# First raw-Bass version of group norm plus shifted-window attention with residual: a hand-semaphored five-engine pipeline with a two-bank PSUM ring and split fp16 operands

A Trainium2 kernel in raw Bass, reviewed for correctness before it was run.

## The reference

~~~python
import numpy as np
import jax
import jax.numpy as jnp
def _softmax(x, axis=-1):
    return jax.nn.softmax(x, axis=axis)
def _gelu(x):
    return jax.nn.gelu(x, approximate=True)
def _silu(x):
    return jax.nn.silu(x)
def _sigmoid(x):
    return jax.nn.sigmoid(x)
def _layernorm(x, axis=-1, eps=1e-5):
    m = jnp.mean(x, axis=axis, keepdims=True)
    v = jnp.var(x, axis=axis, keepdims=True)
    return (x - m) / jnp.sqrt(v + eps)
def _scatter_add(tgt, idx, src, axis=0):
    return tgt.at[idx].add(src)
def _segment_sum(src, seg, n):
    return jax.ops.segment_sum(src, seg, n)
kernel_name = 'mk_conv_preact_d1_conv_nhwc64_b6db6b'
def setup_inputs(seed: int = 0):
    np.random.seed(seed)
    _w = jnp.asarray
    def _rec_inputs():
        import jax
        import jax.numpy as jnp
        _gk = jax.random.key(seed)
        x = 1.648e-05 + 1 * jax.random.normal(jax.random.fold_in(_gk, 1), (4, 192, 192, 64), jnp.float32)
        return x
    x = _rec_inputs()
    def _L0_conv_setup():
        import jax, jax.numpy as jnp
        import numpy as np
        WS = (8, 8)
        HEADS = 8
        DH = 64
        SHIFT = (4, 4)
        SCALE = DH ** (-0.5)
        key = jax.random.key(seed)
        ks = jax.random.split(key, 5)
        dim = 64
        inner = HEADS * DH
        b, h, w = (4, 192, 192)
        x = jax.random.normal(ks[0], (b, h, w, dim), dtype=jnp.float32)
        Wq = jax.random.normal(ks[1], (dim, inner), dtype=jnp.float32) * dim ** (-0.5)
        Wkv = jax.random.normal(ks[2], (dim, 2 * inner), dtype=jnp.float32) * dim ** (-0.5)
        Wo = jax.random.normal(ks[3], (inner, dim), dtype=jnp.float32) * inner ** (-0.5)
        bo = jnp.zeros((dim,), dtype=jnp.float32)
        seq_l = WS[0] * WS[1]
        pos_emb = jax.random.normal(ks[4], (1, HEADS, seq_l, seq_l), dtype=jnp.float32)
        return {'x': x, 'Wq': Wq, 'Wkv': Wkv, 'Wo': Wo, 'bo': bo, 'pos_emb': pos_emb}
    _L0_conv_all = _L0_conv_setup()
    _L0_conv_in = {k: v for k, v in _L0_conv_all.items() if k in ('Wq', 'Wkv', 'Wo', 'bo', 'pos_emb', )}
    del _L0_conv_all
    return {
        "x": x,
        "L0_conv_Wq": _L0_conv_in["Wq"],
        "L0_conv_Wkv": _L0_conv_in["Wkv"],
        "L0_conv_Wo": _L0_conv_in["Wo"],
        "L0_conv_bo": _L0_conv_in["bo"],
        "L0_conv_pos_emb": _L0_conv_in["pos_emb"],
    }
def reference(x, L0_conv_Wq, L0_conv_Wkv, L0_conv_Wo, L0_conv_bo, L0_conv_pos_emb):
    import jax
    import jax.numpy as jnp
    def _L0_conv_ref(x, Wq, Wkv, Wo, bo, pos_emb):
        import jax, jax.numpy as jnp
        import numpy as np
        WS = (8, 8)
        HEADS = 8
        DH = 64
        SHIFT = (4, 4)
        SCALE = DH ** (-0.5)
        b, h, w, c = x.shape
        L = WS[0] * WS[1]
        if SHIFT[0] > 0:
            x = jnp.roll(x, shift=(-SHIFT[0], -SHIFT[1]), axis=(1, 2))
        nw = b * (h // WS[0]) * (w // WS[1])
        x_inp = x.reshape(nw, L, c)
        q = x_inp @ Wq
        kv = x_inp @ Wkv
        k, v = jnp.split(kv, 2, axis=-1)
        q = q.reshape(nw, HEADS, L, DH) * SCALE
        k = k.reshape(nw, HEADS, L, DH)
        v = v.reshape(nw, HEADS, L, DH)
        sim = jnp.einsum('bhid,bhjd->bhij', q, k) + pos_emb
        attn = jax.nn.softmax(sim, axis=-1)
        out = jnp.einsum('bhij,bhjd->bhid', attn, v)
        out = out.reshape(nw, L, HEADS * DH)
        out = out @ Wo + bo
        out = out.reshape(b, h, w, c)
        if SHIFT[0] > 0:
            out = jnp.roll(out, shift=(SHIFT[0], SHIFT[1]), axis=(1, 2))
        return out
    def _gn(v, G=32, eps=1e-5):
        B_, H_, W_, C_ = v.shape
        g = v.reshape(B_, H_, W_, G, C_ // G)
        m = jnp.mean(g, axis=(1, 2, 4), keepdims=True)
        s = jnp.var(g, axis=(1, 2, 4), keepdims=True)
        return ((g - m) / jnp.sqrt(s + eps)).reshape(v.shape)
    def _ln_c(v, eps=1e-6):
        m = jnp.mean(v, axis=-1, keepdims=True)
        s = jnp.var(v, axis=-1, keepdims=True)
        return (v - m) / jnp.sqrt(s + eps)
    def _ln_t(v, eps=1e-5):
        m = jnp.mean(v, axis=-1, keepdims=True)
        s = jnp.var(v, axis=-1, keepdims=True)
        return (v - m) / jnp.sqrt(s + eps)
    def _to_tokens(v):
        B_, H_, W_, C_ = v.shape
        return v.reshape(B_, H_ * W_, C_)
    def _from_tokens(t, like):
        return t.reshape(like.shape)
    x = x + _L0_conv_ref(_gn(x), L0_conv_Wq, L0_conv_Wkv, L0_conv_Wo, L0_conv_bo, L0_conv_pos_emb)
    return x
_drawn_inputs = setup_inputs
def setup_inputs(seed=0):
    import zlib
    import numpy as np
    out = dict(_drawn_inputs(seed))
    spreads = {'L0_conv_bo': (0.0, 0.1)}
    factors = {}
    for name, (base, spread) in spreads.items():
        noise = np.random.default_rng([zlib.crc32(name.encode()), seed]).standard_normal(out[name].shape)
        drawn = base * np.exp(spread * noise) if base else spread * noise
        out[name] = jnp.asarray(drawn.astype(out[name].dtype))
    for name, factor in factors.items():
        out[name] = (out[name] * factor).astype(out[name].dtype)
    return out
~~~

## The kernel

A first version; none has passed the check yet.

The kernel computes x plus windowed attention of the group-normalised x in one launch. A prologue gathers per-group statistics. A software pipeline of 576 slots then handles two windows of two image sets each, with the next step's projections interleaved into the current step's softmax and matmuls. The data operands of the projections and the attention are split into fp16 high and low parts so that matmuls keep near-fp32 accuracy. All ordering comes from counting semaphores whose targets are closed formulas of the slot number T, so one loop body serves the steady state.

~~~python
import concourse.bass as bass
from concourse import mybir
from contextlib import ExitStack
F32 = mybir.dt.float32
F16 = mybir.dt.float16
ALU = mybir.AluOpType
ACT = mybir.ActivationFunctionType
AX = mybir.AxisListType
P = 128
C = 64
HEADS = 8
DH = 64
L = 64
INNER = HEADS * DH
SLICES = 8
GROUPS = 32
SHIFT = 4
GN_EPS = 1e-5
W_UP = 8.0
WO_UP = 16.0
P_UP = 64.0
SIM_UP = W_UP * W_UP / DH ** -0.5
OUT_DOWN = 1.0 / (P_UP * WO_UP)
TILES = 3
WIN = 2
SETS = 2
STEP_TOK = TILES * WIN * L
U = WIN * HEADS
PROJ = 22
XT = 2
def build(nc, x, wq, wkv, wo, bo, pos, out):
    B, H, W, _ = x.shape
    STEPS = H
    SLOTS = TILES * STEPS
    NIT = STEPS // 2
    IMG_TOK = H * W
    PTOK = IMG_TOK // P
    CHUNK = min(96, PTOK)
    CHUNKS = PTOK // CHUNK
    NCH = B * CHUNKS
    xrow = x.rearrange("b h w c -> (b h) w c")
    orow = out.rearrange("b h w c -> (b h) w c")
    xflat = x.rearrange("b h w c -> b (h w) c")
    v_dram = nc.dram_tensor("v_parts", (2 * TILES * WIN, 4, L, INNER), F16, kind="Internal").ap()
    def ring_before(T):
        n = XT + PROJ + XT
        full = min(T, SLOTS)
        steps, part = full // TILES, full % TILES
        n += PROJ * min(steps, STEPS - 1) + XT * min(steps, STEPS - 2)
        if steps + 1 < STEPS:
            n += [0, 8, 16][part]
        return n + max(0, T - 2)
    def parts_before(T):
        full = min(T, SLOTS)
        steps, part = full // TILES, full % TILES
        return PROJ + PROJ * min(steps, STEPS - 1) + ([0, 8, 16][part] if steps + 1 < STEPS else 0)
    class Slot:
        def __init__(self, it, u):
            self.it, self.u = it, u
            self.number = 6 * it + u if isinstance(it, int) else None
            self.tile = u % TILES
            self.step_parity = (u // TILES) % 2
        def at(self, f):
            if self.number is not None:
                return f(self.number)
            one, two = f(6 + self.u), f(12 + self.u)
            return self.it * (two - one) + (2 * one - two)
        def has(self, f):
            return f(self.number) if self.number is not None else f(6 + self.u)
        def step(self, ahead=0):
            return self.at(lambda T: T // TILES + ahead)
    def wait(eng, sem, slot, f):
        v = slot.at(f)
        if not isinstance(v, int) or v > 0:
            eng.wait_ge(sem, v)
    def slots(eng, run):
        for u in range(6):
            run(Slot(0, u))
        with eng.Fori(1, NIT - 1) as it:
            for u in range(6):
                run(Slot(it, u))
        for u in range(8):
            run(Slot(NIT - 1, u))
    def ring_list(tt):
        if tt == 0:
            return [("q", s) for s in range(8)]
        if tt == 1:
            return [("v", i) for i in range(6)] + [("k", 0), ("k", 1)]
        return [("k", s) for s in range(2, 8)]
    in_slots = lambda T: T < SLOTS
    has_next = lambda T: T // TILES + 1 < STEPS and T < SLOTS
    has_next2 = lambda T: T // TILES + 2 < STEPS and T < SLOTS
    ctx = ExitStack()
    with ctx:
        def sb(name, shape, dt):
            return ctx.enter_context(nc.sbuf_tensor(name, shape, dt))
        def pb(name, shape, dt):
            return ctx.enter_context(nc.psum_tensor(name, shape, dt))
        def sem(name):
            return ctx.enter_context(nc.semaphore(name))
        ident = sb("ident", [P, P], F32)
        ident16 = sb("ident16", [P, P], F16)
        ident_up = sb("ident_up", [P, P], F16)
        w_qkv = sb("w_qkv", [P, 2, 3 * INNER], F16)
        w_out = sb("w_out", [P, 2, SLICES, P], F16)
        pos_sb = sb("pos_sb", [P, 2, HEADS * L], F16)
        bo_sb = sb("bo_sb", [P, C], F32)
        gn_tab = sb("gn_tab", [P, 2, STEPS, SETS], F32)
        x_in = sb("x_in", [P, 2, TILES * WIN, C], F32)
        x_res = sb("x_res", [P, 2, TILES * WIN, C], F32)
        x_dup = sb("x_dup", [P, TILES * WIN, 2, C], F32)
        xn = sb("xn", [P, SETS, STEP_TOK], F32)
        xs = sb("xs", [P, SETS, STEP_TOK], F16)
        q_sb = sb("q_sb", [P, TILES, 2, U * L], F16)
        k_sb = sb("k_sb", [P, 2, 2, TILES * U * L], F16)
        v_sb = sb("v_sb", [P, TILES, 4, INNER], F16)
        q_bd = sb("q_bd", [P, TILES, 2 * U, P], F16)
        v_bd = sb("v_bd", [P, TILES, 4 * HEADS, P], F16)
        e_in = sb("e_in", [P, WIN, HEADS, L], F32)
        pe_f = sb("pe_f", [P, WIN, HEADS, L], F32)
        pn_f = sb("pn_f", [P, WIN, HEADS, L], F32)
        row_max = sb("row_max", [P, WIN, HEADS], F32)
        row_sum = sb("row_sum", [P, WIN, HEADS], F32)
        row_sum_s = sb("row_sum_s", [P, WIN, HEADS], F32)
        row_inv = sb("row_inv", [P, WIN, HEADS], F32)
        p_hi = sb("p_hi", [P, 2, HEADS, WIN * L], F16)
        p_lo = sb("p_lo", [P, 2, HEADS, WIN * L], F16)
        pt_hi = sb("pt_hi", [P, HEADS, SETS * L], F16)
        pt_lo = sb("pt_lo", [P, HEADS, SETS * L], F16)
        o_hi = sb("o_hi", [P, SLICES, SETS, L], F16)
        o_lo = sb("o_lo", [P, SLICES, SETS, L], F16)
        y_sb = sb("y_sb", [P, 2, TILES * WIN, C], F32)
        ring = [pb(f"ring{i}", [P, 512], F32) for i in range(2)]
        s_ps = [pb(f"s_ps{i}", [P, HEADS, L], F32) for i in range(WIN)]
        pt_ps = [pb(f"pt_ps{i}", [P, HEADS, P], F16) for i in range(2)]
        o_ps = [pb(f"o_ps{i}", [P, SETS, HEADS // 2, L], F32) for i in range(2)]
        w_loaded = sem("w_loaded")
        stat_loaded = [sem(f"stat_loaded{i}") for i in range(2)]
        stat_used = sem("stat_used")
        consts_made = sem("consts_made")
        ident_made = sem("ident_made")
        bd_cleared = sem("bd_cleared")
        w_hi_made = sem("w_hi_made")
        w_made = sem("w_made")
        gn_step = sem("gn_step")
        gn_sums = sem("gn_sums")
        std_made = sem("std_made")
        gn_made = sem("gn_made")
        xin_loaded = [sem(f"xin_loaded{i}") for i in range(2)]
        xdup_made = sem("xdup_made")
        xs_hi_made = sem("xs_hi_made")
        xs_made = sem("xs_made")
        xb_made = sem("xb_made")
        ring_filled = sem("ring_filled")
        ring_free = sem("ring_free")
        hi_made = sem("hi_made")
        q_loaded = [sem(f"q_loaded{i}") for i in range(TILES)]
        v_stored = [sem(f"v_stored{i}") for i in range(TILES)]
        v_loaded = [sem(f"v_loaded{i}") for i in range(TILES)]
        s_filled = sem("s_filled")
        max_made = sem("max_made")
        sub_made = sem("sub_made")
        exp_made = sem("exp_made")
        sum_made = sem("sum_made")
        sum_scaled = sem("sum_scaled")
        inv_made = sem("inv_made")
        norm_made = sem("norm_made")
        ph_made = sem("ph_made")
        pl_made = sem("pl_made")
        pt_filled = sem("pt_filled")
        pth_made = sem("pth_made")
        ptl_made = sem("ptl_made")
        o_filled = sem("o_filled")
        oh_made = sem("oh_made")
        ol_made = sem("ol_made")
        y_stored = [sem(f"y_stored{i}") for i in range(2)]
        def chunk_view(t):
            flat = t[:, :, :, :].rearrange("p a s c -> p (a s c)").bitcast(F32)
            return flat[:, 0:CHUNK * C].rearrange("p (t c) -> p t c", c=C)
        stat_x = [chunk_view(q_bd), chunk_view(v_bd)]
        w_f = sb("w_f", [P, 2 * INNER], F32)
        stats = sb("stats", [P, NCH, GROUPS, 6], F32)
        gn_pv = sb("gn_pv", [P, B, GROUPS, 2], F32)
        gn_mean = sb("gn_mean", [P, B, GROUPS, 2], F32)
        gn_var = sb("gn_var", [P, B, GROUPS, 2], F32)
        gn_dev = sb("gn_dev", [P, B, GROUPS, 2], F32)
        avg = sb("avg", [P, P], F32)
        gn_c = sb("gn_c", [P, 2, B], F32)
        gn_s = sb("gn_s", [P, B], F32)
        block = ctx.enter_context(nc.Block())
        print("SBUF left", nc.sbuf_bytes_remaining)
        def row_views(t_dram, row, tile_view):
            both = t_dram[bass.ds(row, 2)]
            for r in range(2):
                yield tile_view[:, 2 * r:2 * r + 2, :], both[r, SHIFT:SHIFT + 2 * L, :].rearrange(
                    "(w t) c -> t w c", w=2)
            n = L - SHIFT
            yield tile_view[0:n, 4:6, :], both[:, SHIFT + 2 * L:W, :].rearrange("r t c -> t r c")
            yield tile_view[n:L, 4:6, :], both[:, 0:SHIFT, :].rearrange("r t c -> t r c")
        ROW_DMAS = 4 * SETS * 16
        def move_step(eng, dram, buf, parity, step, semaphore, store):
            for st in range(SETS):
                row = step * 2 + st * 2 * H
                for chip, mem in row_views(dram, row, buf[st * L:(st + 1) * L, parity]):
                    if store:
                        eng.dma_start(mem, chip).then_inc(semaphore, 16)
                    else:
                        eng.dma_start(chip, mem).then_inc(semaphore, 16)
        @block.sync
        def _(sp):
            def load(dst, src):
                sp.dma_start(dst, src).then_inc(w_loaded, 16)
            for half in range(2):
                rows = slice(half * C, (half + 1) * C)
                load(w_f[rows, 0:INNER], wq)
            for half in range(2):
                load(pn_f[half * L:(half + 1) * L, 0], pos.rearrange("a h i j -> i (a h) j"))
                load(pe_f[half * L:(half + 1) * L, 0], wo.rearrange("(s d) c -> d s c", d=DH))
            load(bo_sb[:, :], bo.partition_broadcast(P))
            for ch in range(NCH):
                if ch >= 2:
                    sp.wait_ge(stat_used, ch - 1)
                im, part = ch // CHUNKS, ch % CHUNKS
                src = xflat[im].rearrange("(p t) c -> p t c", p=P)[:, part * CHUNK:(part + 1) * CHUNK, :]
                sp.dma_start(stat_x[ch % 2], src).then_inc(stat_loaded[ch % 2], 16)
                if ch == 1:
                    sp.wait_ge(w_made, 1)
                    for half in range(2):
                        load(w_f[half * C:(half + 1) * C, :], wkv)
            for n in range(2):
                move_step(sp, xrow, x_in, n, n, xin_loaded[n], False)
            sp.wait_ge(bd_cleared, 1)
            def q_blocks(tile):
                src = q_sb[:, tile].rearrange("p a (u i) -> p (a u) i", i=L)
                for st in range(SETS):
                    r = slice(st * DH, (st + 1) * DH)
                    sp.dma_start(q_bd[r, tile, :, r], src[r]).then_inc(q_loaded[tile], 16)
            def v_store(parity, tile):
                for w in range(WIN):
                    dst = v_dram[(parity * TILES + tile) * WIN + w].rearrange("a t n -> t a n")
                    sp.dma_start(dst, v_sb[w * L:(w + 1) * L, tile]).then_inc(v_stored[tile], 16)
            def v_blocks(parity, tile):
                for w in range(WIN):
                    r = slice(w * DH, (w + 1) * DH)
                    src = v_dram[(parity * TILES + tile) * WIN + w].rearrange(
                        "a (h t) (s d) -> (t s) (a h) d", h=HEADS, s=SLICES)
                    sp.dma_start(v_bd[r, tile, :, r], src).then_inc(v_loaded[tile], 16)
            sp.wait_ge(ring_free, XT + 8)
            for tile in range(TILES):
                q_blocks(tile)
            for tile in range(TILES):
                sp.wait_ge(ring_free, XT + 8 + 2 * (tile + 1))
                v_store(0, tile)
            sp.wait_ge(v_stored[0], 32)
            v_blocks(0, 0)
            def slot(s):
                tt, par = s.tile, s.step_parity
                nxt = 1 - par
                if tt == 0:
                    if s.has(has_next2):
                        wait(sp, xb_made, s, lambda T: T // TILES + 1)
                        wait(sp, xdup_made, s, lambda T: T // TILES + 1)
                        move_step(sp, xrow, x_in, par, s.step(2), xin_loaded[par], False)
                    if s.has(in_slots):
                        wait(sp, v_stored[1], s, lambda T: 32 * (T // TILES + 1))
                        wait(sp, o_filled, s, lambda T: 2 * (T - TILES + 2))
                        v_blocks(par, 1)
                    if s.has(has_next):
                        wait(sp, ring_free, s, lambda T: ring_before(T) + min(1, max(0, T - 1)) + 8)
                        wait(sp, s_filled, s, lambda T: 2 * (T + 1))
                        q_blocks(0)
                if tt == 1:
                    if s.has(in_slots):
                        wait(sp, v_stored[2], s, lambda T: 32 * (T // TILES + 1))
                        wait(sp, o_filled, s, lambda T: 2 * (T - TILES + 1))
                        v_blocks(par, 2)
                    if s.has(has_next):
                        wait(sp, s_filled, s, lambda T: 2 * (T + 1))
                        q_blocks(1)
                        for tile in range(TILES):
                            wait(sp, v_loaded[tile], s, lambda T: 32 * (T // TILES))
                            wait(sp, ring_free, s, lambda T: ring_before(T) + (T >= 2) + 2 * (tile + 1))
                            v_store(nxt, tile)
                    if s.has(lambda T: T >= 4):
                        wait(sp, ring_free, s, lambda T: ring_before(T) + 1)
                        move_step(sp, orow, y_sb, nxt, s.step(-1), y_stored[nxt], True)
                if tt == 2 and s.has(in_slots):
                    if s.has(has_next):
                        wait(sp, v_stored[0], s, lambda T: 32 * (T // TILES + 2))
                        wait(sp, o_filled, s, lambda T: 2 * (T - 1))
                        v_blocks(nxt, 0)
                        wait(sp, s_filled, s, lambda T: 2 * (T + 1))
                        q_blocks(2)
            slots(sp, slot)
            for parity in range(2):
                sp.wait_ge(y_stored[parity], ROW_DMAS * NIT)
        def hi_view(kind, n, par):
            return part_view(kind, n, par, 0)
        def part_view(kind, n, par, part):
            if kind == "q":
                return q_sb[:, :, part, :].rearrange("p a (u s) -> p a u s", s=SLICES)[:, :, :, n]
            if kind == "k":
                return k_sb[:, par, part, :].rearrange("p (u s) -> p u s", s=SLICES)[:, :, n]
            return v_sb[:, n // 2, 2 * part + n % 2, :]
        def o_view(t, hf, st):
            return t[:, :, st, hf * (L // 2):(hf + 1) * (L // 2)]
        def o_src(hf, st):
            return o_ps[hf][:, st, :, :].rearrange("p h (t s) -> p s (h t)", s=SLICES)
        @block.gpsimd
        def _(pool):
            pool.memset(ident[:, :], 0.0).then_inc(ident_made, 1)
            pool.wait_ge(ident_made, 1)
            pool.affine_select(out=ident[:, :], in_=ident[:, :], compare_op=ALU.not_equal, fill=1.0,
                               base=0, pattern=[[-1, P]], channel_multiplier=1).then_inc(ident_made, 1)
            pool.memset(avg[:, :], 1.0 / P).then_inc(consts_made, 1)
            pool.memset(w_out[:, :, :, :].rearrange("p a s c -> p (a s c)"), 0.0).then_inc(consts_made, 1)
            pool.wait_ge(stat_used, NCH)
            pool.memset(q_bd[:, :, :, :].rearrange("p a s c -> p (a s c)").bitcast(F32), 0.0)
            pool.memset(v_bd[:, :, :, :].rearrange("p a s c -> p (a s c)").bitcast(F32), 0.0).then_inc(bd_cleared, 1)
            def dup(sl, parity):
                wait(pool, xin_loaded[parity], sl, lambda T: ROW_DMAS * ((T // TILES + 2) // 2 + 1))
                wait(pool, ring_filled, sl, lambda T: ring_before(T - 1))
                pool.tensor_copy(x_dup[:, :, :, :], x_in[:, parity, :, None, :].broadcast_to(
                    [P, TILES * WIN, 2, C])).then_inc(xdup_made, 1)
            def first_dup(n):
                pool.wait_ge(xin_loaded[n], ROW_DMAS)
                if n:
                    pool.wait_ge(ring_filled, XT)
                pool.tensor_copy(x_dup[:, :, :, :], x_in[:, n, :, None, :].broadcast_to(
                    [P, TILES * WIN, 2, C])).then_inc(xdup_made, 1)
            def low_x():
                return pool.tensor_tensor(xs[C:P, :, :], xn[C:P, :, :], xs[C:P, :, :], ALU.subtract)
            def add_bias(parity):
                pool.tensor_tensor(x_res[:, parity], x_in[:, parity],
                                   bo_sb[:, None, :].broadcast_to([P, TILES * WIN, C]),
                                   ALU.add).then_inc(xb_made, 1)
            first_dup(0)
            pool.wait_ge(w_loaded, 7 * 16)
            add_bias(0)
            pool.wait_ge(xs_hi_made, 1)
            low_x().then_inc(xs_made, 1)
            first_dup(1)
            def slot(s):
                if not s.has(in_slots):
                    return
                tt, par = s.tile, s.step_parity
                if tt == 0 and s.has(has_next):
                    wait(pool, xs_hi_made, s, lambda T: T // TILES + 2)
                    low_x().then_inc(xs_made, 1)
                for w in range(WIN):
                    wait(pool, inv_made, s, lambda T: 2 * T + w + 1)
                    wait(pool, ph_made, s, lambda T: 2 * (T - 1) + w + 1)
                    wait(pool, pl_made, s, lambda T: 2 * (T - 1) + w + 1)
                    pool.tensor_tensor(pn_f[:, w], pe_f[:, w], row_inv[:, w, :, None].broadcast_to([P, HEADS, L]),
                                       ALU.mult).then_inc(norm_made, 1)
                if tt == 1:
                    if s.has(has_next2):
                        dup(s, par)
                for w in range(WIN):
                    wait(pool, ph_made, s, lambda T: 2 * T + w + 1)
                    hi = p_hi[:, s.u % 2, :, w * L:(w + 1) * L]
                    lo = p_lo[:, s.u % 2, :, w * L:(w + 1) * L]
                    pool.tensor_tensor(lo, pn_f[:, w], hi, ALU.subtract).then_inc(pl_made, 1)
                if tt == 1 and s.has(has_next):
                    wait(pool, ring_free, s, lambda T: ring_before(T) + (T >= 2))
                    add_bias(1 - par)
            slots(pool, slot)
        @block.scalar
        def _(act):
            act.wait_ge(ident_made, 2)
            nc.scalar.activation(ident16[:, :], ident[:, :], ACT.Copy)
            nc.scalar.activation(ident_up[:, :], ident[:, :], ACT.Copy, scale=SIM_UP).then_inc(w_hi_made, 1)
            act.wait_ge(w_loaded, 7 * 16)
            act.wait_ge(consts_made, 2)
            nc.scalar.activation(w_qkv[:, 0, 0:INNER], w_f[:, 0:INNER], ACT.Copy, scale=W_UP)
            nc.scalar.activation(pos_sb[:, 0, :], pn_f[:, 0].rearrange("p h j -> p (h j)"), ACT.Copy)
            for half in range(2):
                r = slice(half * C, (half + 1) * C)
                last = nc.scalar.activation(w_out[r, 0, :, r], pe_f[r, 0], ACT.Copy, scale=WO_UP)
            last.then_inc(w_hi_made, 1)
            act.wait_ge(w_loaded, 9 * 16)
            nc.scalar.activation(w_qkv[:, 0, INNER:3 * INNER], w_f[:, :], ACT.Copy, scale=W_UP).then_inc(w_hi_made, 1)
            act.wait_ge(gn_step, 5)
            nc.scalar.activation(gn_s[:, :], gn_c[:, 1, :], ACT.Sqrt).then_inc(std_made, 1)
            def hi_part(kind, n, par, ring_bank):
                src = ring[ring_bank]
                if kind == "q":
                    return nc.scalar.activation(hi_view(kind, n, par), src[:, 0:STEP_TOK].rearrange(
                        "p (a u) -> p a u", a=TILES), ACT.Copy)
                if kind == "k":
                    return nc.scalar.activation(hi_view(kind, n, par), src[:, 0:STEP_TOK], ACT.Copy)
                return nc.scalar.activation(hi_view(kind, n, par), src[:, :], ACT.Copy, scale=1.0 / W_UP)
            def xs_hi():
                nc.scalar.activation(xs[:, :, :], xn[:, :, :], ACT.Copy).then_inc(xs_hi_made, 1)
            act.wait_ge(ring_free, XT)
            xs_hi()
            for i, (kind, n) in enumerate(ring_list(0) + ring_list(1) + ring_list(2)):
                act.wait_ge(ring_filled, XT + i + 1)
                hi_part(kind, n, 0, (XT + i) % 2).then_inc(hi_made, 1)
            act.wait_ge(ring_free, XT + PROJ + XT)
            xs_hi()
            def exps(s, w):
                wait(act, sub_made, s, lambda T: 2 * T + w + 1)
                wait(act, norm_made, s, lambda T: 2 * (T - 1) + w + 1)
                nc.scalar.activation(pe_f[:, w], e_in[:, w], ACT.Exp, scale=1.0 / SIM_UP).then_inc(exp_made, 1)
            def p_high(s, w):
                wait(act, norm_made, s, lambda T: 2 * T + w + 1)
                wait(act, pt_filled, s, lambda T: 2 * (T - 2) + 2)
                nc.scalar.activation(p_hi[:, s.u % 2, :, w * L:(w + 1) * L], pn_f[:, w], ACT.Copy).then_inc(ph_made, 1)
            def parts(s, lo, hi):
                nxt = 1 - s.step_parity
                for i, (kind, n) in list(enumerate(ring_list(s.tile)))[lo:hi]:
                    if kind == "q" and n == 0:
                        for tile in range(TILES):
                            wait(act, q_loaded[tile], s, lambda T: 32 * (T // TILES + 1))
                    if kind == "k" and n == 0:
                        wait(act, s_filled, s, lambda T: 2 * (T - 1))
                    if kind == "v" and n % 2 == 0:
                        wait(act, v_stored[n // 2], s, lambda T: 32 * (T // TILES + 1))
                    number = lambda T: ring_before(T) + (T >= 2) + i
                    wait(act, ring_filled, s, lambda T: number(T) + 1)
                    hi_part(kind, n, nxt, number(6 + s.u) % 2).then_inc(hi_made, 1)
            def o_high(s, hf):
                wait(act, o_filled, s, lambda T: 2 * (T - 1) + hf + 1)
                wait(act, ring_filled, s, lambda T: ring_before(T) + 1)
                for st in range(SETS):
                    nxt = nc.scalar.activation(o_view(o_hi, hf, st), o_src(hf, st), ACT.Copy)
                nxt.then_inc(oh_made, 1)
            def slot(s):
                live, ahead = s.has(in_slots), s.has(has_next)
                before = s.has(lambda T: 1 <= T <= SLOTS)
                if live:
                    exps(s, 0)
                    exps(s, 1)
                if ahead:
                    parts(s, 0, 4)
                if before:
                    wait(act, pt_filled, s, lambda T: 2 * (T - 1) + 1)
                    wait(act, o_filled, s, lambda T: 2 * (T - 1))
                    nc.scalar.activation(pt_hi[:, :, :], pt_ps[0][:, :, :], ACT.Copy).then_inc(pth_made, 1)
                if live:
                    p_high(s, 0)
                if ahead:
                    parts(s, 4, 8)
                if live:
                    p_high(s, 1)
                if before:
                    o_high(s, 0)
                    o_high(s, 1)
                if s.tile == 2 and s.has(has_next2):
                    wait(act, ring_free, s, lambda T: ring_before(T + 1))
                    xs_hi()
            slots(act, slot)
        @block.vector
        def _(dve):
            dve.wait_ge(w_hi_made, 2)
            nc.vector.scalar_tensor_tensor(out=w_qkv[:, 1, 0:INNER], in0=w_f[:, 0:INNER], scalar=W_UP,
                                           in1=w_qkv[:, 0, 0:INNER], op0=ALU.mult, op1=ALU.subtract)
            nc.vector.tensor_tensor(pos_sb[:, 1, :], pn_f[:, 0].rearrange("p h j -> p (h j)"), pos_sb[:, 0, :],
                                    ALU.subtract)
            for half in range(2):
                r = slice(half * C, (half + 1) * C)
                last = nc.vector.scalar_tensor_tensor(out=w_out[r, 1, :, r], in0=pe_f[r, 0], scalar=WO_UP,
                                                      in1=w_out[r, 0, :, r], op0=ALU.mult, op1=ALU.subtract)
            last.then_inc(w_made, 1)
            dve.wait_ge(w_hi_made, 3)
            nc.vector.scalar_tensor_tensor(out=w_qkv[:, 1, INNER:3 * INNER], in0=w_f[:, :], scalar=W_UP,
                                           in1=w_qkv[:, 0, INNER:3 * INNER], op0=ALU.mult,
                                           op1=ALU.subtract).then_inc(w_made, 1)
            for ch in range(NCH):
                dve.wait_ge(stat_loaded[ch % 2], 16 * (ch // 2 + 1))
                for g in range(GROUPS):
                    last = nc.vector.bn_stats(stats[:, ch, g, :], stat_x[ch % 2][:, :, 2 * g:2 * g + 2])
                last.then_inc(stat_used, 1)
            dve.wait_ge(stat_used, NCH)
            for im in range(B):
                for g in range(GROUPS):
                    last = nc.vector.bn_aggr(gn_pv[:, im, g, :], stats[:, im * CHUNKS:(im + 1) * CHUNKS, g, :])
            last.then_inc(gn_step, 1)
            dve.wait_ge(gn_step, 1)
            shape = [P, B, GROUPS, 2]
            nc.vector.tensor_copy(gn_mean[:, :, :, :], gn_pv[:, :, :, 0:1].broadcast_to(shape))
            nc.vector.tensor_copy(gn_var[:, :, :, :], gn_pv[:, :, :, 1:2].broadcast_to(shape)).then_inc(gn_step, 1)
            dve.wait_ge(gn_sums, 1)
            flat = lambda t: t[:, :, :, :].rearrange("p b g e -> p (b g e)")
            nc.vector.tensor_copy(gn_c[:, 0, :], ring[1][:, 0:B])
            nc.vector.tensor_tensor(flat(gn_dev), flat(gn_mean), ring[0][:, 0:P * B // 1][:, 0:B * C], ALU.subtract).then_inc(gn_step, 1)
            dve.wait_ge(gn_step, 3)
            nc.vector.tensor_tensor(flat(gn_mean), flat(gn_dev), flat(gn_dev), ALU.mult).then_inc(gn_made, 1)
            dve.wait_ge(gn_made, 1)
            nc.vector.tensor_tensor(flat(gn_dev), flat(gn_mean), flat(gn_var), ALU.add).then_inc(gn_step, 1)
            dve.wait_ge(gn_sums, 2)
            nc.vector.tensor_scalar(gn_c[:, 1, :], ring[1][:, 0:B], GN_EPS, None, ALU.add).then_inc(gn_step, 1)
            dve.wait_ge(std_made, 1)
            nc.vector.reciprocal(gn_c[:, 1, :], gn_s[:, :]).then_inc(gn_made, 1)
            dve.wait_ge(gn_made, 2)
            for what in range(2):
                for pair in range(2):
                    for st in range(SETS):
                        col = gn_c[:, what, 2 * st + pair:2 * st + pair + 1]
                        last = nc.vector.tensor_copy(gn_tab[:, what, pair * STEPS // 2:(pair + 1) * STEPS // 2, st],
                                                     col.broadcast_to([P, STEPS // 2]))
            last.then_inc(gn_made, 1)
            dve.wait_ge(gn_made, 3)
            def normalize(piece, bank, step):
                src = ring[bank][:, 0:STEP_TOK].rearrange("p (w t) -> p w t", w=3)
                for st in range(SETS):
                    dst = xn[:, st, piece * 3 * L:(piece + 1) * 3 * L].rearrange("p (w t) -> p w t", w=3)
                    mean, inv = (gn_tab[:, what, bass.ds(step, 1), st] for what in range(2))
                    last = nc.vector.tensor_scalar(dst, src[:, :, st * L:(st + 1) * L], mean, inv,
                                                   ALU.subtract, ALU.mult)
                last.then_inc(ring_free, 1)
            def low_part(kind, n, par, bank):
                src = ring[bank]
                hi, lo = part_view(kind, n, par, 0), part_view(kind, n, par, 1)
                if kind == "q":
                    src = src[:, 0:STEP_TOK].rearrange("p (a u) -> p a u", a=TILES)
                    ins = nc.vector.tensor_tensor(lo, src, hi, ALU.subtract)
                elif kind == "k":
                    ins = nc.vector.tensor_tensor(lo, src[:, 0:STEP_TOK], hi, ALU.subtract)
                else:
                    ins = nc.vector.scalar_tensor_tensor(out=lo, in0=src[:, :], scalar=1.0 / W_UP, in1=hi,
                                                         op0=ALU.mult, op1=ALU.subtract)
                ins.then_inc(ring_free, 1)
            for piece in range(XT):
                dve.wait_ge(ring_filled, piece + 1)
                normalize(piece, piece % 2, 0)
            for i, (kind, n) in enumerate(ring_list(0) + ring_list(1) + ring_list(2)):
                dve.wait_ge(hi_made, i + 1)
                low_part(kind, n, 0, (XT + i) % 2)
            dve.wait_ge(xs_made, 1)
            for piece in range(XT):
                dve.wait_ge(ring_filled, XT + PROJ + piece + 1)
                normalize(piece, (XT + PROJ + piece) % 2, 1)
            def max_sub(s, w):
                wait(dve, s_filled, s, lambda T: 2 * T + w + 1)
                nc.vector.reduce_max(row_max[:, w], s_ps[w][:, :, :], AX.X).then_inc(max_made, 1)
                wait(dve, max_made, s, lambda T: 2 * T + w + 1)
                wait(dve, exp_made, s, lambda T: 2 * (T - 1) + w + 1)
                nc.vector.tensor_tensor(e_in[:, w], s_ps[w][:, :, :], row_max[:, w, :, None].broadcast_to(
                    [P, HEADS, L]), ALU.subtract).then_inc(sub_made, 1)
            def sums(s, w):
                wait(dve, exp_made, s, lambda T: 2 * T + w + 1)
                nc.vector.reduce_sum(row_sum[:, w], pe_f[:, w], AX.X).then_inc(sum_made, 1)
            def scaled(s, w):
                wait(dve, sum_made, s, lambda T: 2 * T + w + 1)
                nc.vector.tensor_scalar(row_sum_s[:, w], row_sum[:, w], 1.0 / P_UP, None,
                                        ALU.mult).then_inc(sum_scaled, 1)
            def inverse(s, w):
                wait(dve, sum_scaled, s, lambda T: 2 * T + w + 1)
                nc.vector.reciprocal(row_inv[:, w], row_sum_s[:, w]).then_inc(inv_made, 1)
            def parts(s, which):
                for i in which:
                    kind, n = ring_list(s.tile)[i]
                    wait(dve, hi_made, s, lambda T: parts_before(T) + i + 1)
                    low_part(kind, n, 1 - s.step_parity, (ring_before(6 + s.u) + 1 + i) % 2)
            def o_low(s, hf):
                wait(dve, oh_made, s, lambda T: 2 * (T - 1) + hf + 1)
                for st in range(SETS):
                    last = nc.vector.tensor_tensor(o_view(o_lo, hf, st), o_src(hf, st), o_view(o_hi, hf, st),
                                                   ALU.subtract)
                last.then_inc(ol_made, 1)
            def slot(s):
                live, ahead = s.has(in_slots), s.has(has_next)
                before = s.has(lambda T: 1 <= T <= SLOTS)
                if live:
                    max_sub(s, 0)
                    max_sub(s, 1)
                if s.has(lambda T: T >= 2):
                    tile = (s.u - 2) % TILES
                    par = ((s.u - 2) // TILES) % 2
                    wait(dve, ring_filled, s, lambda T: ring_before(T) + 1)
                    wait(dve, xb_made, s, lambda T: (T - 2) // TILES + 1)
                    if tile == 0:
                        wait(dve, y_stored[par], s, lambda T: ROW_DMAS * ((T - 2) // TILES // 2))
                    nc.vector.scalar_tensor_tensor(
                        out=y_sb[:, par, 2 * tile:2 * tile + 2, :].rearrange("p w c -> p (w c)"),
                        in0=ring[ring_before(6 + s.u) % 2][:, 0:P], scalar=OUT_DOWN,
                        in1=x_res[:, par, 2 * tile:2 * tile + 2, :].rearrange("p w c -> p (w c)"),
                        op0=ALU.mult, op1=ALU.add).then_inc(ring_free, 1)
                if ahead:
                    parts(s, [0])
                if live:
                    sums(s, 0)
                if ahead:
                    parts(s, [1])
                if live:
                    scaled(s, 0)
                    sums(s, 1)
                    inverse(s, 0)
                    scaled(s, 1)
                if ahead:
                    parts(s, [2])
                if live:
                    inverse(s, 1)
                if ahead:
                    parts(s, [3])
                if before:
                    wait(dve, pt_filled, s, lambda T: 2 * (T - 1) + 2)
                    wait(dve, o_filled, s, lambda T: 2 * (T - 1))
                    nc.vector.tensor_copy(pt_lo[:, :, :], pt_ps[1][:, :, :]).then_inc(ptl_made, 1)
                if ahead:
                    parts(s, range(4, len(ring_list(s.tile))))
                if before:
                    o_low(s, 0)
                    o_low(s, 1)
                if s.tile == 2 and s.has(has_next2):
                    wait(dve, xs_made, s, lambda T: T // TILES + 2)
                    for piece in range(XT):
                        wait(dve, ring_filled, s, lambda T: ring_before(T) + 1 + 6 + piece + 1)
                        normalize(piece, (ring_before(6 + s.u) + 1 + 6 + piece) % 2, s.step(2))
            slots(dve, slot)
        @block.tensor
        def _(pe):
            mm = nc.tensor.matmul
            pe.wait_ge(consts_made, 1)
            pe.wait_ge(gn_step, 2)
            mean = gn_mean[:, :, :, :].rearrange("p b g e -> p b (g e)")
            dev = gn_dev[:, :, :, :].rearrange("p b g e -> p b (g e)")
            mm(ring[0][:, 0:B * C], avg[:, :], gn_mean[:, :, :, :].rearrange("p b g e -> p (b g e)"),
               start=True, stop=True)
            for t, at in ((mean, 1), (dev, 2)):
                if at == 2:
                    pe.wait_ge(gn_step, 4)
                for im in range(B):
                    for half in range(2):
                        last = mm(ring[1][half * C:(half + 1) * C, im:im + 1], t[:, im, :], avg[:, 0:1],
                                  start=True, stop=True)
                last.then_inc(gn_sums, 1)
            def transpose_x(piece, bank):
                for j in range(3):
                    last = nc.tensor.transpose(ring[bank][:, j * P:(j + 1) * P],
                                               x_dup[:, 3 * piece + j].rearrange("p a c -> p (a c)"), ident[:, :])
                last.then_inc(ring_filled, 1)
            def project(kind, n, bank):
                if kind == "v":
                    tile, st = n // 2, n % 2
                    for part in range(2):
                        last = mm(ring[bank][:, :], xs[:, st, tile * P:(tile + 1) * P],
                                  w_qkv[:, part, 2 * INNER:3 * INNER], start=part == 0, stop=part == 1)
                else:
                    col = (INNER if kind == "k" else 0) + n * DH
                    for part in range(2):
                        for st in range(SETS):
                            last = mm(ring[bank][st * DH:(st + 1) * DH, 0:STEP_TOK],
                                      w_qkv[:, part, col:col + DH], xs[:, st, :],
                                      start=part == 0, stop=part == 1)
                last.then_inc(ring_filled, 1)
            pe.wait_ge(gn_made, 3)
            pe.wait_ge(ident_made, 2)
            pe.wait_ge(xdup_made, 1)
            for piece in range(XT):
                transpose_x(piece, piece % 2)
            pe.wait_ge(w_made, 2)
            pe.wait_ge(xs_made, 1)
            for i, (kind, n) in enumerate(ring_list(0) + ring_list(1) + ring_list(2)):
                pe.wait_ge(ring_free, XT + i - 1)
                project(kind, n, (XT + i) % 2)
            pe.wait_ge(xdup_made, 2)
            for piece in range(XT):
                pe.wait_ge(ring_free, XT + PROJ + piece - 1)
                transpose_x(piece, (XT + PROJ + piece) % 2)
            def scores(s, w):
                if w == 0:
                    wait(pe, q_loaded[s.tile], s, lambda T: 32 * (T // TILES + 1))
                    wait(pe, ring_free, s, lambda T: ring_before(T - T % TILES))
                wait(pe, sub_made, s, lambda T: 2 * (T - 1) + w + 1)
                bank = s_ps[w]
                for part in range(2):
                    mm(bank[:, :, :].rearrange("p h j -> p (h j)"), ident_up[:, :], pos_sb[:, part, :],
                       start=part == 0, stop=False)
                for h in range(HEADS):
                    u = w * HEADS + h
                    key = (s.tile * U + u) * L
                    for qp, kp in ((0, 0), (0, 1), (1, 0)):
                        last = mm(bank[:, h, :], q_bd[:, s.tile, qp * U + u, :],
                                  k_sb[:, s.step_parity, kp, key:key + L], start=False,
                                  stop=h == HEADS - 1 and qp == 1)
                last.then_inc(s_filled, 1)
            def output(s):
                wait(pe, ol_made, s, lambda T: 2 * (T - 2) + 2)
                wait(pe, ring_free, s, lambda T: ring_before(T) - 1)
                bank = ring[ring_before(6 + s.u) % 2]
                for sl in range(SLICES):
                    for i, (o, part) in enumerate(((o_hi, 0), (o_hi, 1), (o_lo, 0))):
                        last = mm(bank[:, 0:P], o[:, sl].rearrange("p a t -> p (a t)"), w_out[:, part, sl, :],
                                  start=sl == 0 and i == 0, stop=sl == SLICES - 1 and i == 2)
                last.then_inc(ring_filled, 1)
            def parts(s, lo, hi):
                for i, (kind, n) in list(enumerate(ring_list(s.tile)))[lo:hi]:
                    if s.tile == 0 and i == 0:
                        wait(pe, xs_made, s, lambda T: T // TILES + 2)
                    wait(pe, ring_free, s, lambda T: ring_before(T) + (T >= 2) + i - 1)
                    project(kind, n, (ring_before(6 + s.u) + 1 + i) % 2)
            def transpose_p(s):
                par = (s.u - 1) % 2
                wait(pe, pl_made, s, lambda T: 2 * (T - 1) + 2)
                for bank, src, freed in ((0, p_hi, pth_made), (1, p_lo, ptl_made)):
                    wait(pe, freed, s, lambda T: T - 1)
                    for h in range(HEADS):
                        last = nc.tensor.transpose(pt_ps[bank][:, h, :], src[:, par, h, :], ident16[:, :])
                    last.then_inc(pt_filled, 1)
            def weigh(s):
                tile = (s.u - 1) % TILES
                wait(pe, pth_made, s, lambda T: T)
                wait(pe, ptl_made, s, lambda T: T)
                wait(pe, v_loaded[tile], s, lambda T: 32 * ((T - 1) // TILES + 1))
                for hf in range(2):
                    wait(pe, ol_made, s, lambda T: 2 * (T - 2) + hf + 1)
                    for st in range(SETS):
                        for h4 in range(HEADS // 2):
                            h = hf * (HEADS // 2) + h4
                            for i, (vp, p) in enumerate(((0, pt_hi), (0, pt_lo), (1, pt_hi))):
                                last = mm(o_ps[hf][:, st, h4, :], v_bd[:, tile, (2 * vp + st) * HEADS + h, :],
                                          p[:, h, st * L:(st + 1) * L],
                                          start=i == 0, stop=i == 2)
                    last.then_inc(o_filled, 1)
            def slot(s):
                live, ahead = s.has(in_slots), s.has(has_next)
                before = s.has(lambda T: 1 <= T <= SLOTS)
                if live:
                    scores(s, 0)
                    scores(s, 1)
                if s.has(lambda T: T >= 2):
                    output(s)
                if ahead:
                    parts(s, 0, 4)
                if before:
                    transpose_p(s)
                if ahead:
                    parts(s, 4, 8)
                if before:
                    weigh(s)
                if s.tile == 2 and s.has(has_next2):
                    wait(pe, xdup_made, s, lambda T: T // TILES + 3)
                    for piece in range(XT):
                        wait(pe, ring_free, s, lambda T: ring_before(T) + 1 + 6 + piece - 1)
                        transpose_x(piece, (ring_before(6 + s.u) + 1 + 6 + piece) % 2)
            slots(pe, slot)
_INS = ["x", "L0_conv_Wq", "L0_conv_Wkv", "L0_conv_Wo", "L0_conv_bo", "L0_conv_pos_emb"]
def kernel(**inputs):
    import numpy as _np
    import concourse.bacc as _bacc
    from concourse import mybir as _mybir
    from concourse.bass_utils import run_bass_kernel_spmd as _run
    nc = _bacc.Bacc("TRN2", target_bir_lowering=False, num_devices=1)
    arrays, args = {}, []
    for name in _INS:
        a = _np.ascontiguousarray(inputs[name])
        arrays[f"in_{name}_dram"] = a
        args.append(nc.dram_tensor(f"in_{name}_dram", a.shape, _mybir.dt.from_np(a.dtype), kind="ExternalInput").ap())
    shape = arrays["in_x_dram"].shape
    args.append(nc.dram_tensor("out_0_dram", shape, _mybir.dt.float32, kind="ExternalOutput").ap())
    build(nc, *args)
    r = _run(nc, [arrays], core_ids=[0])
    return r.results[0]["out_0_dram"]
~~~

## The check

The check is the build for the chip, then a run in the instruction-level simulator with its race detector on. The run must end, and the outputs must be finite and agree with the reference within bounds. The ways it can end:

A. it passes
B. a data race: two accesses to the same memory (SBUF, PSUM or DRAM) that nothing orders, a PSUM bank conflict among them
C. a semaphore race: a wait that different increments can meet, or an increment or clear that is not ordered with a wait and can change what the wait sees
D. deadlock or hang: instructions wait on each other for ever, whether the build finds the cycle, the simulator stops, or the run times out
E. NaN or inf turns up in an output or on the way
F. wrong values: finite, but they differ from the reference by more than the check allows
G. a read of memory that was never written or still holds another tile's data, or an access out of bounds
H. the build refuses the kernel: no space, an operand or instruction that the hardware rules do not allow, or a check of the builder such as low-precision accumulation
I. the chip stops the program with an error

## The review, before the run

**Space and build.** SBUF sums to about 175 KiB per partition. PSUM is exactly eight banks: ring 2, `s_ps` 2, `pt_ps` 2, `o_ps` 2. The fp16 transposes write contiguous, aligned rows of 128. No DVE op takes two PSUM inputs, and Pool never touches PSUM.

**Layout and numerics.** The q/k slice interleave, the v reshape through `v_dram`, the block-diagonal `q_bd`/`v_bd`, and `o_src` match the reference reshapes. The scales 512, 64 and 16 cancel. Both block-diagonal buffers are cleared before use. No uninitialised read found.

**Orderings found safe**
- `s_ps`: rewritten after `sub_made`.
- `pt_ps`: after `pth_made`/`ptl_made`.
- `o_ps`: after `ol_made`.
- `k_sb`: parity plus `s_filled >= 2*(T-1)`.
- `q_sb`: all three `q_loaded`.
- `v_sb`: `v_stored`.
- `x_in`: `xb_made` and `xdup_made`.
- `y_sb`: `y_stored`, final count 128*96.
- `p_hi`: `pt_filled >= 2*(T-1)`.
- Loop extrapolation is linear up to T = 569. The tail banks for T = 572 to 577 still alternate.
- Walking the waits slot by slot gives no cycle.

**Ring banks at start-up.** Wait targets use the true count `ring_before(T)`, but banks come from `(ring_before(6 + s.u) + 1 + i) % 2`, which assumes an output at the head of each slot. T = 0 and T = 1 have no output.
- `ring_before(0)` = 26 and `ring_before(6)` = 78. T = 0 parts are uses 26..33 in banks (79+i)%2, so use 33 sits in bank 0.
- `ring_before(1)` = 34 and `ring_before(7)` = 87. The first part of T = 1 is use 34 in bank 88%2 = 0.
- Uses 33 and 34 are therefore neighbours in the same bank. In steady state an output in bank 1 sits between them.
- PE's wait before use 34 is `ring_before(T) + (T >= 2) + i - 1` = 33, which proves only uses 0..32 freed. DVE's `low_part` of use 33, and possibly ACT's `hi_part`, may still be reading `ring[0]` when the v projection overwrites it.
- Other waits do not cover it. `scores` at T = 1 asks `ring_free >= ring_before(0)` = 26, `q_loaded[1] >= 32` and `sub_made >= 2`, all earlier than DVE's use 33.
- The matching repeat from use 25 to 26 (bank 1) is safe, because `scores` at T = 0 waits for `ring_free >= 26`.

The scores matmuls may usually hide this in time, but nothing orders it. It is also the PE-write against reader pairing on one bank that the Trainium skill's page "PSUM — Partial Sum Buffer" lists as a collision.

**`v_bd` tile 2.** Weighing tile index X brings `o_filled` to 2(X+1).
- tt = 0 reloads tile 1, last used by index T-2. It waits `2 * (T - TILES + 2)` = 2(T-1), which is right.
- tt = 2 reloads tile 0 and waits 2(T-1), which is right.
- tt = 1 reloads tile 2, last used by index T-2. It waits `2 * (T - TILES + 1)` = 2(T-2), one tile short.

At T = 4 SP needs 6 and waits for 4. The weigh of tile 2 runs at the end of PE slot 3. SP's earlier waits there (`s_filled >= 8`, and `ring_free` covering the eight q parts) are met by PE work issued before that weigh. The `v_blocks(par, 2)` DMA can overwrite `v_bd[:, 2]` while matmuls read it. This repeats every step.

**Least trusted.** The T = 0 to T = 1 ring handover, which comes first in time, then the tt = 1 `o_filled` wait. Both are unordered accesses to live memory. A happens-before detector should report the ring as a write against an unfinished read.

A 0.03, B 0.80, C 0.04, D 0.03, E 0.01, F 0.03, G 0.01, H 0.04, I 0.01

Forecast: B

## The result

The version failed with a data race.

~~~text
RaceCondition: Serialization hazard (Pool instruction with Q7 core 4 reading SBUF partitions 64-79 then Pool instruction with Q7 core 0 reading SBUF partitions 64-79): the earlier instruction is Pool instruction #13 and engine Pool is only synchronized with Pool instructions through #12 when the current instruction issues; two Q7 cores both reading, or both writing, the same 16 SBUF partitions at the same time can corrupt data and hang the Pool engine (seen on trn2 hardware). Make the Pool engine wait for the earlier instruction's completion before it issues the current one.
Earlier instruction:
I-611 :  PL TensorTensor wait:S[w_loaded]>=112 out=[dt.float32@x_res_set:[[768, 128], [1, 384]]] in=[dt.float32@x_in_set:[[768, 128], [1, 384]], dt.float32@bo_sb_set:[[64, 128], [0, 6], [1, 64]]] op=AluOpType.add  update:S[xb_made]++1
Current instruction:
I-613 :  PL TensorTensor wait:S[xs_hi_made]>=1 out=[dt.float16@xs_set+49152:[[768, 64], [1, 768]]] in=[dt.float32@xn_set+49152:[[768, 64], [1, 768]], dt.float16@xs_set+49152:[[768, 64], [1, 768]]] op=AluOpType.subtract  update:S[xs_made]++1
~~~

## The repair

A later version passed the same check. Against the failing version:

~~~diff
--- before.py
+++ after.py
@@ -67,6 +67,8 @@
             return self.it * (two - one) + (2 * one - two)
         def has(self, f):
             return f(self.number) if self.number is not None else f(6 + self.u)
+        def bank(self, f):
+            return (f(self.number) if self.number is not None else f(6 + self.u)) % 2
         def step(self, ahead=0):
             return self.at(lambda T: T // TILES + ahead)
     def wait(eng, sem, slot, f):
@@ -263,7 +265,7 @@
                         move_step(sp, xrow, x_in, par, s.step(2), xin_loaded[par], False)
                     if s.has(in_slots):
                         wait(sp, v_stored[1], s, lambda T: 32 * (T // TILES + 1))
-                        wait(sp, o_filled, s, lambda T: 2 * (T - TILES + 2))
+                        wait(sp, o_filled, s, lambda T: 2 * (T - 1))
                         v_blocks(par, 1)
                     if s.has(has_next):
                         wait(sp, ring_free, s, lambda T: ring_before(T) + min(1, max(0, T - 1)) + 8)
@@ -272,7 +274,7 @@
                 if tt == 1:
                     if s.has(in_slots):
                         wait(sp, v_stored[2], s, lambda T: 32 * (T // TILES + 1))
-                        wait(sp, o_filled, s, lambda T: 2 * (T - TILES + 1))
+                        wait(sp, o_filled, s, lambda T: 2 * (T - 1))
                         v_blocks(par, 2)
                     if s.has(has_next):
                         wait(sp, s_filled, s, lambda T: 2 * (T + 1))
@@ -337,8 +339,11 @@
             first_dup(0)
             pool.wait_ge(w_loaded, 7 * 16)
             add_bias(0)
+            pool.wait_ge(xb_made, 1)
+            pool.wait_ge(bd_cleared, 1)
             pool.wait_ge(xs_hi_made, 1)
             low_x().then_inc(xs_made, 1)
+            pool.wait_ge(xs_made, 1)
             first_dup(1)
             def slot(s):
                 if not s.has(in_slots):
@@ -346,7 +351,11 @@
                 tt, par = s.tile, s.step_parity
                 if tt == 0 and s.has(has_next):
                     wait(pool, xs_hi_made, s, lambda T: T // TILES + 2)
+                    wait(pool, pl_made, s, lambda T: 2 * T)
+                    if s.number == 0:
+                        pool.wait_ge(xdup_made, 2)
                     low_x().then_inc(xs_made, 1)
+                    wait(pool, xs_made, s, lambda T: T // TILES + 2)
                 for w in range(WIN):
                     wait(pool, inv_made, s, lambda T: 2 * T + w + 1)
                     wait(pool, ph_made, s, lambda T: 2 * (T - 1) + w + 1)
@@ -419,7 +428,7 @@
                         wait(act, v_stored[n // 2], s, lambda T: 32 * (T // TILES + 1))
                     number = lambda T: ring_before(T) + (T >= 2) + i
                     wait(act, ring_filled, s, lambda T: number(T) + 1)
-                    hi_part(kind, n, nxt, number(6 + s.u) % 2).then_inc(hi_made, 1)
+                    hi_part(kind, n, nxt, s.bank(number)).then_inc(hi_made, 1)
             def o_high(s, hf):
                 wait(act, o_filled, s, lambda T: 2 * (T - 1) + hf + 1)
                 wait(act, ring_filled, s, lambda T: ring_before(T) + 1)
@@ -553,7 +562,7 @@
                 for i in which:
                     kind, n = ring_list(s.tile)[i]
                     wait(dve, hi_made, s, lambda T: parts_before(T) + i + 1)
-                    low_part(kind, n, 1 - s.step_parity, (ring_before(6 + s.u) + 1 + i) % 2)
+                    low_part(kind, n, 1 - s.step_parity, s.bank(lambda T: ring_before(T) + (T >= 2) + i))
             def o_low(s, hf):
                 wait(dve, oh_made, s, lambda T: 2 * (T - 1) + hf + 1)
                 for st in range(SETS):
@@ -575,7 +584,7 @@
                         wait(dve, y_stored[par], s, lambda T: ROW_DMAS * ((T - 2) // TILES // 2))
                     nc.vector.scalar_tensor_tensor(
                         out=y_sb[:, par, 2 * tile:2 * tile + 2, :].rearrange("p w c -> p (w c)"),
-                        in0=ring[ring_before(6 + s.u) % 2][:, 0:P], scalar=OUT_DOWN,
+                        in0=ring[s.bank(ring_before)][:, 0:P], scalar=OUT_DOWN,
                         in1=x_res[:, par, 2 * tile:2 * tile + 2, :].rearrange("p w c -> p (w c)"),
                         op0=ALU.mult, op1=ALU.add).then_inc(ring_free, 1)
                 if ahead:
@@ -608,7 +617,7 @@
                     wait(dve, xs_made, s, lambda T: T // TILES + 2)
                     for piece in range(XT):
                         wait(dve, ring_filled, s, lambda T: ring_before(T) + 1 + 6 + piece + 1)
-                        normalize(piece, (ring_before(6 + s.u) + 1 + 6 + piece) % 2, s.step(2))
+                        normalize(piece, s.bank(lambda T: ring_before(T) + (T >= 2) + 6 + piece), s.step(2))
             slots(dve, slot)
         @block.tensor
         def _(pe):
@@ -680,7 +689,7 @@
             def output(s):
                 wait(pe, ol_made, s, lambda T: 2 * (T - 2) + 2)
                 wait(pe, ring_free, s, lambda T: ring_before(T) - 1)
-                bank = ring[ring_before(6 + s.u) % 2]
+                bank = ring[s.bank(ring_before)]
                 for sl in range(SLICES):
                     for i, (o, part) in enumerate(((o_hi, 0), (o_hi, 1), (o_lo, 0))):
                         last = mm(bank[:, 0:P], o[:, sl].rearrange("p a t -> p (a t)"), w_out[:, part, sl, :],
@@ -691,7 +700,7 @@
                     if s.tile == 0 and i == 0:
                         wait(pe, xs_made, s, lambda T: T // TILES + 2)
                     wait(pe, ring_free, s, lambda T: ring_before(T) + (T >= 2) + i - 1)
-                    project(kind, n, (ring_before(6 + s.u) + 1 + i) % 2)
+                    project(kind, n, s.bank(lambda T: ring_before(T) + (T >= 2) + i))
             def transpose_p(s):
                 par = (s.u - 1) % 2
                 wait(pe, pl_made, s, lambda T: 2 * (T - 1) + 2)
@@ -735,7 +744,7 @@
                     wait(pe, xdup_made, s, lambda T: T // TILES + 3)
                     for piece in range(XT):
                         wait(pe, ring_free, s, lambda T: ring_before(T) + 1 + 6 + piece - 1)
-                        transpose_x(piece, (ring_before(6 + s.u) + 1 + 6 + piece) % 2)
+                        transpose_x(piece, s.bank(lambda T: ring_before(T) + (T >= 2) + 6 + piece))
             slots(pe, slot)
 _INS = ["x", "L0_conv_Wq", "L0_conv_Wkv", "L0_conv_Wo", "L0_conv_bo", "L0_conv_pos_emb"]
 def kernel(**inputs):
~~~

## Which parts matter

Each of these was run through the same check:

- the repair without its part at lines 611 to 683 (from `normalize(piece, (ring_before(6 + s.u) + 1 + 6 + piece) % 2, s.step(2)`) of the failing version: passed the check
- only the part of the repair at lines 275 to 342 (from `wait(sp, o_filled, s, lambda T: 2 * (T - TILES + 1))`) of the failing version: failed with a data race ("PsumBankConflict: PSUM bank conflict (core 0): PE WRITE(ring0) and the earlier DVE READ(ring0) both use PSUM bank 0, partitions 0-31, and nothing orders them: the earlier instruction is DVE instruction #581 and engine PE is only synchronized with DVE instructions through #580. Two engines may not access one 2048-byte PSUM bank within the same 32-partition quadrant at the same time, reads included and whether or not their bytes overlap (here partitions 0-127 on DVE and 0-127 on PE): the bank is one single-ported RAM per partition and the hardware does not")
- the repair without its part at lines 349 to 422 (from `low_x().then_inc(xs_made, 1)`) of the failing version: failed with a data race ("PsumBankConflict: PSUM bank conflict (core 0): Activation READ(ring1) and the earlier PE WRITE(ring1) both use PSUM bank 1, partitions 0-31, and nothing orders them: the earlier instruction is PE instruction #164 and engine Activation is only synchronized with PE instructions through #161. Two engines may not access one 2048-byte PSUM bank within the same 32-partition quadrant at the same time, reads included and whether or not their bytes overlap (here partitions 0-63 on PE and 0-127 on Activation): the bank is one single-ported RAM per partition and th")
- the repair without its part at lines 556 to 578 (from `low_part(kind, n, 1 - s.step_parity, (ring_before(6 + s.u) + 1 + i) % `) of the failing version: failed with a data race ("PsumBankConflict: PSUM bank conflict (core 0): DVE READ(ring1) and the earlier PE WRITE(ring1) both use PSUM bank 1, partitions 0-31, and nothing orders them: the earlier instruction is PE instruction #164 and engine DVE is only synchronized with PE instructions through #161. Two engines may not access one 2048-byte PSUM bank within the same 32-partition quadrant at the same time, reads included and whether or not their bytes overlap (here partitions 0-63 on PE and 0-127 on DVE): the bank is one single-ported RAM per partition and the hardware does not a")
- the repair without its part at lines 694 to 738 (from `project(kind, n, (ring_before(6 + s.u) + 1 + i) % 2)`) of the failing version: failed with a data race ("PsumBankConflict: PSUM bank conflict (core 0): Activation READ(ring0) and the earlier PE WRITE(ring0) both use PSUM bank 0, partitions 0-31, and nothing orders them: the earlier instruction is PE instruction #164 and engine Activation is only synchronized with PE instructions through #161. Two engines may not access one 2048-byte PSUM bank within the same 32-partition quadrant at the same time, reads included and whether or not their bytes overlap (here partitions 0-63 on PE and 0-127 on Activation): the bank is one single-ported RAM per partition and th")
- only the part of the repair at lines 70 to 266 (from `def step(self, ahead=0):`) of the failing version: failed with a data race, as before

## Why

**The reported pair.** It lies in Pool's prologue, in this order:

- `first_dup(0)`
- `add_bias(0)` (I-611): 128 partitions, increments `xb_made`
- `pool.wait_ge(xs_hi_made, 1)`
- `low_x().then_inc(xs_made, 1)` (I-613): `xs[C:P]` and `xn[C:P]`, 64 partitions from partition 64

The message puts partitions 64-79 on Q7 core 4 in the first instruction and on core 0 in the second. Two different cores may therefore read the same 16 partitions at the same time, and the message asks for a wait on completion of the first instruction.

The wait on `xs_hi_made` does not supply that. It goes back through ACT's `act.wait_ge(ring_free, XT)`, DVE's `normalize`, PE's `transpose_x` and `pe.wait_ge(xdup_made, 1)`. It thus covers Pool only as far as `first_dup(0)`. Nothing on that chain waits for `xb_made`, which fits "only synchronized with Pool instructions through #12" when I-611 is #13.

**Pool repair.** `pool.wait_ge(xb_made, 1)` supplies the missing completion. With only the part at lines 275 to 342, the Pool message was gone and a PSUM conflict came instead. That part also holds the `bd_cleared` and `xs_made` waits and the SP change, so no run isolates a single line.

By reading:

- `pool.wait_ge(xs_made, 1)` closes the mirror pair, `low_x` then `first_dup(1)`. `ring_filled >= 2` does not cover it.
- In the slots, `pl_made >= 2 * T` closes `low_x` against the previous slot's `lo` subtractions from T = 3 on. PE's `transpose_p` had waited one slot less.
- `bd_cleared`, `xdup_made >= 2` at T = 0 and the `xs_made` wait in the slot look already implied. The last follows because DVE's `parts(s, [0])` comes before `inverse(s, 0)`.

None of these readings was run alone.

**The second fault.** The 275 to 342 run failed with PE writing `ring0` against a DVE read of `ring0`, one DVE instruction short. Bank formulas evaluated at `6 + s.u` add an output that T = 0 lacks.

Use 26 + i goes to bank (79 + i) % 2, so use 33 is in bank 0. Use 34, the first v projection of T = 1, goes to 88 % 2 = 0. PE waits for `ring_free >= 33`, which frees uses 0 to 32 only. The PE write covers partitions 0-127, as a v projection does.

`s.bank(...)` uses the true number in unrolled slots, so neighbouring uses alternate. This cures the fault. Three lines must change together: `hi_part`, `low_part` and `project`. Leaving out the part that holds any one of them gave a bank conflict, because writer and reader then disagree at T = 0. Those three runs show mixed formulas, not the original fault.

**Lines that do nothing.**

- The run without lines 611 to 683 (`normalize` and `output`) passed. Both act only from T = 2, where the old parity equals the true one.
- By the same arithmetic the `y_sb` read and the `transpose_x` bank change nothing (not run alone).
- `2 * (T - TILES + 2)` to `2 * (T - 1)` is the same number with TILES = 3.
- The part at lines 70 to 266 alone failed as before: it holds that SP line and the `bank` method, which nothing calls without the other parts.

**Not settled.** The `v_bd` tile 2 wait, `2 * (T - TILES + 1)`, is one weigh short: 4 instead of 6 at T = 4. Its repair is right by count, but no run isolated it. The run without lines 349 to 422 stopped on the bank mismatch, so it does not show whether the slot-level Pool waits are needed.

## On a chip

Yes, by the tool's message: two Q7 cores reading the same 16 partitions at once "can corrupt data and hang the Pool engine (seen on trn2 hardware)". The Trainium skill's "GPSIMD Engine Reference" supports the missing order, since consecutive Pool instructions are no barrier between the cores, but it describes stale reads and not this read-read case. The ring conflict behind it has two engines on one bank with nothing ordering them, and that message calls the bank a single-ported RAM.

## The review in hindsight

The letter was right, but the first failure was not among the reasons. "The T = 0 to T = 1 ring handover, which comes first in time" is right between the two faults it names, but neither is the first failure: `add_bias(0)` and `low_x` come earlier, in the prologue. "Orderings found safe" lists hand-overs of buffers, and Pool is named only in "Pool never touches PSUM". The review records no check of Pool against itself.

The code shows the gap. One Pool instruction covers 128 partitions, the next starts at `C`, and the only wait between them, on `xs_hi_made`, does not reach `xb_made`. That a core is counted from the start partition comes from the message. The GPSIMD skill page gives each core its native 16 partitions, so the exact rule was not available from it.

The ring analysis, uses 33 and 34 in `ring[0]` with a wait of 33, was borne out by the run with only lines 275 to 342. The `v_bd` tile 2 count matches a repaired line, but no run confirmed it.

## What to carry to other kernels

On Pool, check every pair of instructions, not only neighbours, whose partition ranges start at different places, reads against reads included. Require a wait or an explicit drain that covers the earlier one's completion, and trace each wait back to see which Pool instruction it really reaches. Where a bank comes from a steady-state formula but the wait from a true count, work out both for the first unrolled slots. When changing such a formula, change the writer and all readers together: the three runs in which they disagreed at T = 0 failed with bank conflicts.
